# A change to a kernel

A Trainium2 kernel in raw Bass. Each change is traced through the code before it is run; then its result is given, and at the end why.

## The inputs

From the reference program:

~~~python
kernel_name = 'mk_hybrid_d1_jaxref_r8_a1f707'
~~~

The reference program's inputs, by name, type and shape:

~~~text
L0_attn_a_x: float32 [8, 512, 128]
L0_attn_a_Wq: float32 [128, 128]
L0_attn_a_Wk: float32 [128, 128]
L0_attn_a_Wv: float32 [128, 128]
L0_attn_a_g_scale: float32 []
L0_attn_b_Wq: float32 [128, 1024]
L0_attn_b_Wk: float32 [128, 1024]
L0_attn_b_Wv: float32 [128, 1024]
L0_attn_b_Wo: float32 [1024, 128]
L0_attn_b_rel_bias_table: float32 [32, 16]
L0_ffn_w_router: float32 [128, 8]
L0_ffn_w1: float32 [8, 128, 512]
L0_ffn_b1: float32 [8, 512]
L0_ffn_w2: float32 [8, 512, 128]
L0_ffn_b2: float32 [8, 128]
~~~

## The kernel

This version passes the check below. Parts that the changes do not touch are left out, as marked.

~~~python
import math
from contextlib import ExitStack
import numpy as np
import concourse.bass as bass
from concourse import mybir
F32 = mybir.dt.float32
F32R = mybir.dt.float32r
BF16 = mybir.dt.bfloat16
I32 = mybir.dt.int32
ALU = mybir.AluOpType
ACT = mybir.ActivationFunctionType
AX = mybir.AxisListType
P = 128
B, S, D = 8, 512, 128
TB = S // P
NT = B * TB
N_TOK = B * S
HEADS = 16
DA = D // HEADS
VW = 32
DH = 64
PAIRS = HEADS // 2
GROUPS = HEADS // 4
HID = 512
HC = HID // P
E_N, TOPK = 8, 2
# ... lines 27 to 34 left out
REL = 1024
WREL = S + (TB - 1) * P
class Signal:
    BASE = 1
    made = []
    def __init__(self, sem, per, primed=True):
        self.sem, self.per, self.base = sem, per, self.BASE if primed else 0
        if primed:
            Signal.made.append(self)
    def at(self, b, k):
        return self.base + b * self.per + k
# ... lines 46 to 48 left out
def wait(eng, signal, b, k):
    eng.wait_ge(signal.sem, signal.at(b, k))
class Chain:
    def __init__(self, eng, sem):
        self.eng, self.sem, self.n = eng, sem, 0
# ... lines 54 to 89 left out
def setup(nc, g, sem):
# ... lines 91 to 94 left out
    with ExitStack() as mem:
# ... lines 96 to 98 left out
        table = mem.enter_context(nc.sbuf_tensor("bias_table", [BUCKETS, HEADS], F32))
        rows = mem.enter_context(nc.sbuf_tensor("bias_rows", [HEADS, REL], F32))
        rows_ps = mem.enter_context(nc.psum_tensor("bias_rows_ps", [HEADS, REL], F32))
# ... lines 102 to 130 left out
        def _(pe):
            pe.wait_ge(table_in, 32)
            for q in range(2):
                last = nc.tensor.matmul(rows_ps[:, q * 512:q * 512 + 512], table[:, :],
# ... lines 135 to 152 left out
def attention_a(nc, g, sem):
    ctx = ExitStack()
    with ctx:
# ... lines 156 to 163 left out
        xT = sb("xT_a", [D, S])
# ... lines 165 to 188 left out
        o_ps = ps("o_ps", S)
# ... lines 190 to 194 left out
        xT_ready = Signal(sem("xT_ready_a"), 1)
        qk_ps = Signal(sem("qk_ps"), 1)
# ... lines 197 to 199 left out
        v_ready = Signal(sem("v_ready"), GROUPS)
# ... lines 201 to 204 left out
        rest_ready = Signal(sem("rest_ready"), 1)
# ... lines 206 to 209 left out
        NCH = 32
        AT_PE = [3, 7, 11, 17]
        AT_ACT = [5, 9, 13, 20, 23]
        s_ready = Signal(sem("s_ready"), NCH)
        p_ready = Signal(sem("p_ready"), NCH)
        av_done = Signal(sem("av_done"), 8)
# ... lines 216 to 218 left out
        res_done = Signal(sem("res_done_a"), 4)
# ... lines 220 to 222 left out
        def _(sp):
# ... lines 224 to 235 left out
                sp.sem_inc(g["passed_sp"], 1)
            def stacks(grp):
                r, heads = 3 * DA, slice(4 * grp, 4 * grp + 4)
                for m in range(3):
                    sp.dma_start(k_stack[m * r:(m + 1) * r, heads, :],
                                 k_dram[:, :, heads, :].rearrange("n d h t -> (n d) h t")).then_inc(stacks_in[grp].sem, 16)
                    sp.dma_start(q_stack[m * r:(m + 1) * r, heads, :],
                                 q_dram[m:m + 3, :, heads, :].rearrange("n d h t -> (n d) h t")).then_inc(stacks_in[grp].sem, 16)
# ... lines 244 to 246 left out
            with sp.Fori(0, B - 1) as b:
                for grp in range(GROUPS):
                    wait(sp, stacks_in[grp], b, 16 * 6)
                    sp.sem_inc(g["passed_sp"], 1)
                parts_to_dram(b + 1)
                for grp in range(GROUPS):
                    wait(sp, s_ready, b, 8 * grp + 8)
                    stacks(grp)
        @block.gpsimd
        def _(pool):
# ... lines 257 to 263 left out
            def move_v(grp):
                heads = slice(4 * grp, 4 * grp + 4)
                nc.gpsimd.tensor_copy(v_ext[:, :, heads, 0:DA], v_stage[:, :, heads, :]).then_inc(v_ready.sem, 1)
# ... lines 267 to 270 left out
            with pool.Fori(0, B - 1) as b:
                norm_pool(nc, pool, g, ln, lnb, b + 1)
                wait(pool, v_staged, b + 1, 1)
                for grp in range(GROUPS):
                    wait(pool, av_done, b, 2 * grp + 2)
                    pool.sem_inc(g["passed_pool"], 1)
                    move_v(grp)
        @block.scalar
        def _(act):
            act.wait_ge(w_ps, 1)
            nc.scalar.activation(w3[:, :], t_ps[:, 0:3 * D], ACT.Copy).then_inc(w_ready, 1)
            act.wait_ge(gs_step, 2)
            def prepare(b, stage):
                if stage == 0:
                    wait(act, xT_ps, b, 1)
                    nc.scalar.activation(xT[:, :], aux_ps[:, 0:S], ACT.Copy).then_inc(xT_ready.sem, 1)
                elif stage == 1:
                    wait(act, v_ps, b, 1)
                    wait(act, v_ready, 0, b * GROUPS)
                    nc.scalar.activation(v_stage[:, :, :, :],
                                         aux_ps[:, S:2 * S].rearrange("p (t h d) -> p t h d", t=TB, h=HEADS),
                                         ACT.Copy).then_inc(v_staged.sem, 1)
                elif stage == 2:
                    wait(act, qk_ps, b, 1)
                    nc.scalar.activation(squares[:, :], aux_ps[:, :], ACT.Square).then_inc(sq_ready.sem, 1)
                elif stage == 3:
                    wait(act, qkT_ps, b, 1)
                    wait(act, parts_out, 0, b * parts_out.per)
                    nc.scalar.activation(parts[:, 0, :, :], aux_ps[:, :].rearrange("p (n t) -> p n t", n=2),
                                         ACT.Copy).then_inc(hi_ready.sem, 1)
                else:
                    wait(act, rest_ready, b, 1)
                    nc.scalar.activation(parts[:, 1, :, :], rest[:, :].rearrange("p (n t) -> p n t", n=2),
                                         ACT.Copy).then_inc(mid_ready.sem, 1)
            def attend(b, more):
                for c in range(NCH):
                    q = c // 4
                    wait(act, s_ready, b, c + 1)
                    if c % 4 == 0:
                        if q >= 2:
                            wait(act, av_done, b, q - 1)
                        else:
                            wait(act, av_done, 0, b * 8)
# ... lines 314 to 323 left out
        def _(dve):
# ... lines 325 to 328 left out
            def prepare(b, stage):
# ... lines 330 to 332 left out
                elif stage == 1:
# ... lines 334 to 351 left out
                    nc.vector.tensor_tensor(qk_unit[:, :, :].rearrange("p t (n d) -> p (t n) d", d=DA),
                                            aux_ps[:, :].rearrange("p (n d) -> p n d", d=DA),
                                            inv_norms[:, :].unsqueeze(2).to_broadcast([P, TB * 2 * HEADS, DA]),
                                            ALU.mult).then_inc(unit_ready.sem, 1)
                else:
                    wait(dve, hi_ready, b, 1)
                    nc.vector.tensor_tensor(rest[:, :], aux_ps[:, :],
                                            parts[:, 0, :, :].rearrange("p n t -> p (n t)"),
                                            ALU.subtract).then_inc(rest_ready.sem, 1)
# ... lines 361 to 364 left out
            def attend(b, grp):
                wait(dve, av_done, b, 2 * grp + 2)
                nc.vector.tensor_copy(o_sb[:, :], o_ps[:, :]).then_inc(o_copied.sem, 1)
# ... lines 368 to 376 left out
                nc.vector.tensor_tensor(x_part, x_part, o_norm[:, :, :, :].rearrange("p t h d -> p t (h d)"),
                                        ALU.add).then_inc(res_done.sem, 1)
            for stage in range(3):
                prepare(0, stage)
            with dve.Fori(0, B - 1) as b:
# ... lines 382 to 388 left out
            for grp in range(GROUPS):
                attend(B - 1, grp)
        @block.tensor
        def _(pe):
            pe.wait_ge(w_in, 48)
            for n in range(3):
                last = nc.tensor.transpose(t_ps[:, n * P:(n + 1) * P], w_raw[:, n, :], g["ident"][:, :])
            last.then_inc(w_ps, 1)
            pe.wait_ge(w_ready, 1)
            def prepare(b, stage):
                if stage == 0:
                    wait(pe, ln.ready, b, TB)
                    wait(pe, lo_ready, 0, b)
                    for i in range(TB):
                        last = nc.tensor.transpose(aux_ps[:, i * P:(i + 1) * P], xn[:, i, :], g["ident"][:, :])
                    last.then_inc(xT_ps.sem, 1)
                elif stage == 1:
                    wait(pe, xT_ready, b, 1)
                    for i in range(TB):
                        last = nc.tensor.matmul(aux_ps[:, S + i * D:S + (i + 1) * D], xT[:, i * P:(i + 1) * P],
                                                w3[:, 2 * D:3 * D], start=True, stop=True)
                    last.then_inc(v_ps.sem, 1)
                elif stage == 2:
                    wait(pe, v_staged, b, 1)
                    for i in range(TB):
                        last = nc.tensor.matmul(aux_ps[:, i * 2 * D:(i + 1) * 2 * D], xT[:, i * P:(i + 1) * P],
                                                w3[:, 0:2 * D], start=True, stop=True)
                    last.then_inc(qk_ps.sem, 1)
                else:
                    wait(pe, unit_ready, b, 1)
                    for n in range(2):
                        for i in range(TB):
                            last = nc.tensor.transpose(aux_ps[:, n * S + i * P:n * S + (i + 1) * P],
                                                       qk_unit[:, i, n * D:(n + 1) * D], g["ident"][:, :])
                    last.then_inc(qkT_ps.sem, 1)
            def scores(b, c):
                q, hh = c // 4, c % 4
                grp, half = q // 2, q % 2
                head = grp * 4 + hh
                if c % 8 == 0:
                    wait(pe, stacks_in[grp], b, 16 * 6)
                if c >= 2:
                    wait(pe, p_ready, b, c - 1)
                for n in range(2):
                    kt = half * 2 + n
                    last = nc.tensor.matmul(score_ps[c % 2][:, n * S:(n + 1) * S],
                                            k_stack[:, head, kt * P:(kt + 1) * P], q_stack[:, head, :],
                                            start=True, stop=True)
                last.then_inc(s_ready.sem, 1)
            def values(b, q, part):
                grp, half, n = q // 2, q % 2, part // 2
                if part == 0:
                    wait(pe, p_ready, b, 4 * q + 4)
                    if half == 0:
                        wait(pe, v_ready, b, grp + 1)
                        if grp >= 1:
                            wait(pe, o_copied, b, grp)
                for hh in (2 * (part % 2), 2 * (part % 2) + 1):
                    last = nc.tensor.matmul(o_ps[hh * VW:(hh + 1) * VW, :],
                                            v_ext[:, half * 2 + n, grp * 4 + hh, :],
                                            probs[q % 2][:, hh, n * S:(n + 1) * S],
                                            start=(half == 0 and n == 0), stop=(half == 1 and n == 1),
                                            skip_group_check=True)
                if part == 3:
                    last.then_inc(av_done.sem, 1)
            def to_tokens(b, grp):
# ... lines 455 to 459 left out
                for i in range(TB):
                    last = nc.tensor.transpose(t_ps[:, i * P:(i + 1) * P], o_sb[:, i * P:(i + 1) * P],
                                               g["ident"][:, :])
                last.then_inc(oT_ps.sem, 1)
            def attend(b, more):
                for q in range(9):
                    if q >= 3 and q % 2 == 1:
                        to_tokens(b, (q - 3) // 2)
                    for part in range(4):
                        if q < 8:
                            scores(b, 4 * q + part)
                        if q >= 1:
                            values(b, q - 1, part)
                        if more and 4 * q + part in AT_PE:
                            prepare(b + 1, AT_PE.index(4 * q + part))
# ... lines 475 to 477 left out
            with pe.Fori(0, B - 1) as b:
                attend(b, True)
            attend(B - 1, False)
def route(nc, g, sem, f):
    ctx = ExitStack()
    with ctx:
# ... lines 484 to 491 left out
        xT = sb("xT", [D, S])
# ... lines 493 to 499 left out
        before = [wide("before0"), wide("before1")]
# ... lines 501 to 513 left out
        xT_ps, xT_ready = Signal(sem(f"xT_ps_r{f}"), 1), Signal(sem(f"xT_ready_r{f}"), 1)
# ... lines 515 to 527 left out
        def _(act):
            with act.Fori(0, B) as b:
                wait(act, xT_ps, b, 1)
                nc.scalar.activation(xT[:, :], T_ps[:, :], ACT.Copy).then_inc(xT_ready.sem, 1)
                for k in range(TOPK):
                    nc.scalar.activation(rows[k][:, bass.ds(b * TB, TB), 0:D], xn[:, :, :],
                                         ACT.Copy).then_inc(rows_ready.sem, 1)
                wait(act, l_ps, b, 1)
                nc.scalar.activation(logits[:, bass.ds(b * TB, TB), :],
                                     L_ps[:, :].rearrange("p (t e) -> p t e", e=E_N),
                                     ACT.Copy).then_inc(l_ready.sem, 1)
# ... lines 539 to 541 left out
        def _(pe):
            pe.wait_ge(w_in, 16)
            with pe.Fori(0, B) as b:
                wait(pe, ln.ready, b, TB)
                wait(pe, xT_ready, 0, b)
                for i in range(TB):
                    last = nc.tensor.transpose(T_ps[:, i * P:(i + 1) * P], xn[:, i, :], g["ident"][:, :])
                last.then_inc(xT_ps.sem, 1)
                wait(pe, xT_ready, b, 1)
                wait(pe, l_ready, 0, b)
                for i in range(TB):
                    last = nc.tensor.matmul(L_ps[:, i * E_N:(i + 1) * E_N], xT[:, i * P:(i + 1) * P],
                                            w_router[:, :], start=True, stop=True)
                last.then_inc(l_ps.sem, 1)
# ... lines 556 to 558 left out
            nc.tensor.matmul(C_ps[:, :], g["ones"][:, :], before[1][:, :, :].rearrange("p t e -> p (t e)"),
                             start=False, stop=True).then_inc(cnt_ps, 1)
        @block.vector
        def _(dve):
            with dve.Fori(0, B) as b:
# ... lines 564 to 573 left out
            wait(dve, l_ready, 0, B)
# ... lines 575 to 577 left out
            for values, m, oh in ((ex, m1, oh1), (ex2, m2, oh2)):
                ch.link(V.tensor_reduce(m[:, :], values[:, :, :], AX.X, ALU.max))
                ch.link(V.tensor_tensor(eq[:, :, :], values[:, :, :], over_e(m), ALU.is_equal))
# ... lines 581 to 583 left out
                if values is ex:
# ... lines 585 to 587 left out
            ch.step(V.memset(before[0][:, 0:1, :], 0.0))
            ch.link(V.tensor_copy(before[0][:, 1:NT, :], chosen[:, 0:NT - 1, :]))
            src = 0
            for sh in (1, 2, 4, 8, 16):
                a, c = before[src], before[1 - src]
# ... lines 593 to 601 left out
            for k, m in enumerate((m1, m2)):
# ... lines 603 to 605 left out
            for k, oh in enumerate((oh1, oh2)):
# ... lines 607 to 615 left out
        def _(pool):
# ... lines 617 to 622 left out
            with pool.Fori(0, B) as b:
# ... lines 624 to 631 left out
def experts(nc, g, sem, f):
    ctx = ExitStack()
    with ctx:
# ... lines 635 to 638 left out
        two = range(2)
# ... lines 640 to 652 left out
        o_ps = [Signal(sem(f"o_ps{f}{n}"), 1) for n in two]
# ... lines 654 to 661 left out
        def _(sp):
            prime(sp)
            with sp.Fori(0, E_N // 2) as pair:
                for n in two:
# ... lines 666 to 670 left out
                    sp.dma_start(b1[n][:, :], g["b1"].rearrange("e (c p) -> e p c", p=P)[e], allow_slow_non_contiguous=True).then_inc(loaded[n].sem, 16)
                    sp.dma_start(b2[n][:, :], g["b2"][e].unsqueeze(0).to_broadcast([P, D])).then_inc(loaded[n].sem, 16)
        @block.tensor
        def _(pe):
            with pe.Fori(0, E_N // 2) as pair:
                for n in two:
# ... lines 677 to 679 left out
                    for c in range(CT):
                        last = nc.tensor.transpose(T_ps[:, c * P:(c + 1) * P], rows[n][:, c, 0:D], g["ident"][:, :])
                    last.then_inc(rT_ps.sem, 1)
# ... lines 683 to 689 left out
                    for c in range(CT):
                        for m in range(HC):
                            last = nc.tensor.matmul(O_ps[n][:, c * D:(c + 1) * D], hT[:, m, c * P:(c + 1) * P],
                                                    w2[n][:, m, :], start=(m == 0), stop=(m == HC - 1))
                    last.then_inc(o_ps[n].sem, 1)
        @block.scalar
        def _(act):
            with act.Fori(0, E_N // 2) as pair:
                for n in two:
                    e = pair * 2 + n
                    wait(act, rT_ps, e, 1)
                    nc.scalar.activation(rT[:, :], T_ps[:, 0:CAP], ACT.Copy).then_inc(rT_ready.sem, 1)
                    wait(act, o_ps[1 - n], 0, pair + n)
# ... lines 703 to 707 left out
        def _(dve):
            with dve.Fori(0, E_N // 2) as pair:
                for n in two:
                    wait(dve, freed[n], 0, pair)
                    wait(dve, o_ps[n], pair, 1)
# ... lines 713 to 719 left out
        def _(pool):
            for e in range(E_N):
# ... lines 722 to 728 left out
                if e >= 1:
                    pool.wait_ge(sent[1 - n], 16 * CT * ((e + 1) // 2))
                    pool.sem_inc(freed[1 - n].sem, 1)
            pool.wait_ge(sent[1], 16 * CT * (E_N // 2))
def combine(nc, g, sem, f, last):
    with ExitStack() as ctx:
# ... lines 735 to 737 left out
        y_d = g["y_pairs"][f].rearrange("(b t p k) d -> b p t k d", b=B, t=TB, k=TOPK)
        @block.sync
        def _(sp):
            for b in range(B):
# ... lines 742 to 746 left out
        def _(dve):
            for b in range(B):
# ... lines 749 to 754 left out
        def _(act):
            if last:
                for b in range(B):
# ... lines 758 to 760 left out
                act.wait_ge(x_out, 16 * B)
def attention_b(nc, g, sem):
    ctx = ExitStack()
    with ctx:
# ... lines 765 to 768 left out
        two = range(2)
# ... lines 770 to 773 left out
        xT = sb("xT_b", [D, S])
        wq = sb("wq", [D, HEADS * DH])
        wk = sb("wk", [D, HEADS * DH])
        wv = sb("wv", [D, HEADS * DH])
        wo = sb("wo", [P, PAIRS, D])
        bias = sb("bias", [P, HEADS, WREL])
        v = sb("v_b", [P, TB, HEADS * DH])
        q_both = [[sb(f"q_both{n}{s}", [P, S], F32R) for s in two] for n in two]
        k_high = [[sb(f"k_high{n}{s}", [P, S], F32R) for s in two] for n in two]
        k_rest = [[sb(f"k_rest{n}{s}", [P, S], F32R) for s in two] for n in two]
        q_rest = [sb(f"q_rest{n}", [P, S], F32R) for n in two]
# ... lines 785 to 789 left out
        inv = [sb(f"inv{n}", [P, 2, TB]) for n in two]
        inv_row = [sb(f"inv_row{n}", [P, S]) for n in two]
        pT = [sb(f"pT{n}", [P, TB, S]) for n in two]
        ctxT = sb("ctxT", [P, PAIRS, S])
        s_ps = [ps(f"s_ps{n}", S) for n in two]
        p_ps = [ps(f"p_ps{n}", S) for n in two]
        o_ps = ps("o_psb", S)
        q_ps = [ps(f"q_ps{n}", S) for n in two]
        y_ps = ps("y_ps", S)
        w_in, bias_in = sem("wb_in"), sem("bias_in")
# ... lines 800 to 822 stand in the diff
            for dst, name in ((wq, "b_Wq"), (wk, "b_Wk"), (wv, "b_Wv")):
                sp.dma_start(dst[:, :], g[name]).then_inc(w_in, 16)
            sp.dma_start(wo[:, :, :], g["b_Wo"].rearrange("(n p) d -> p n d", p=P)).then_inc(w_in, 16)
            flat = g["bias_skew"].rearrange("h p r -> h (p r)")
            for h in range(HEADS):
                row = flat[h, P - 1:P - 1 + P * (REL - 1)].rearrange("(p r) -> p r", r=REL - 1)[:, 0:WREL]
# ... lines 829 to 851 stand in the diff
            def inverse_rows(b, n):
# ... lines 853 to 859 stand in the diff
                    wait(pool, ctx_ready, b, n - 1)
                else:
# ... lines 862 to 916 stand in the diff
                else:
                    wait(pe, biased_ready, 0, b * NQ)
                q_i = q_both[n % 2][s][:, i * P:(i + 1) * P]
                nc.tensor.matmul(s_ps[c % 2][:, :], q_i, k_high[n % 2][s][:, :], start=True, stop=False)
                nc.tensor.matmul(s_ps[c % 2][:, :], q_i, k_rest[n % 2][s][:, :], start=False, stop=True).then_inc(s_ready.sem, 1)
            def turn(b, h, kt):
                c = h * TB + kt
                if kt == 0:
                    wait(pe, p_ready, b, (h + 1) * TB)
                if c >= 2:
                    wait(pe, pT_ready, b, c - 1)
                else:
                    wait(pe, pT_ready, 0, b * NQ)
                for i in range(TB):
# ... lines 931 to 985 stand in the diff
                wait(act, xT_ps, b, 1)
                nc.scalar.activation(xT[:, :], y_ps[:, :], ACT.Copy).then_inc(xT_ready.sem, 1)
# ... lines 988 to 1009 stand in the diff
                        else:
                            wait(act, inv_ready, 0, b * PAIRS)
                nc.scalar.activation(probs[h % 2][:, i, :], biased[c % 2][:, :], ACT.Exp,
                                     bias=neg_top[h % 2][:, i:i + 1],
                                     accum_out=sums[(h // 2) % 2][:, h % 2, i:i + 1]).then_inc(p_ready.sem, 1)
# ... lines 1015 to 1074 stand in the diff
                    wait(dve, p_ready, b, c - 1)
                else:
                    wait(dve, p_ready, 0, b * NQ)
                wait(dve, s_ready, b, c + 1)
                dve.sem_inc(g["passed"], 1)
                off = (TB - 1 - i) * P
                nc.vector.tensor_tensor_reduce(out=biased[c % 2][:, :], in0=s_ps[c % 2][:, :],
                                               in1=bias[:, h, off:off + S], scale=1.0, scalar=-3.0e38,
                                               op0=ALU.add, op1=ALU.max,
                                               accum_out=top[h % 2][:, i:i + 1]).then_inc(biased_ready.sem, 1)
                wait(dve, biased_ready, b, c + 1)
                nc.vector.tensor_scalar(neg_top[h % 2][:, i:i + 1], top[h % 2][:, i:i + 1], -1.0, None,
                                        ALU.mult).then_inc(neg_ready.sem, 1)
            def invert(b, n):
                wait(dve, p_ready, b, (2 * n + 2) * TB)
                nc.vector.reciprocal(inv[n % 2][:, :, :], sums[n % 2][:, :, :]).then_inc(inv_ready.sem, 1)
            def finish(b, n):
# ... lines 1092 to 1125 stand in the diff
        def sem(name):
            return ctx.enter_context(nc.semaphore(name))
        def sb(name, shape, dt=F32):
            return ctx.enter_context(nc.sbuf_tensor(name, shape, dt))
        g["x_res"] = sb("x_res", [P, NT, D])
        g["ident"] = sb("ident", [P, P])
        g["ones"] = sb("ones_sq", [P, P])
        g["upper"] = sb("upper", [P, P])
        g["neg_half"] = sb("neg_half", [P, 8])
        g["scratch"] = sb("const_flag", [P, 1])
        g["consts_ready"] = sem("consts_ready")
        g["passed"] = sem("passed")
        g["passed_sp"] = sem("passed_sp")
        g["passed_pool"] = sem("passed_pool")
        g["bias_skew"] = nc.dram_tensor("bias_skew", (HEADS, P, REL), F32, kind="Internal").ap()
        g["q_parts"] = nc.dram_tensor("q_parts", (5, DA, HEADS, S), BF16, kind="Internal").ap()
        g["k_parts"] = nc.dram_tensor("k_parts", (3, DA, HEADS, S), BF16, kind="Internal").ap()
        g["inv_rows"] = nc.dram_tensor("inv_rows", (PAIRS, 2, TB, P), F32, kind="Internal").ap()
# ... lines 1144 to 1166 left out
def kernel(**inputs):
# ... lines 1168 to 1180 left out
    g["out"] = nc.dram_tensor("out_0", (B, S, D), F32, kind="ExternalOutput").ap()
# ... lines 1182 to 1184 left out
~~~

## The check

Each version is built for the chip and then run in the instruction-level simulator with its race detector on. The run must end, and the outputs must be finite and agree with the reference within bounds. A version can fail by a data race, a semaphore race, a deadlock, NaN or inf, wrong values, a read of memory that it has not written, or a refusal by the build. The simulator fills memory that was never written with NaN and refuses most reads of bytes that still belong to an earlier tile.

## Change 1, to the kernel above

~~~diff
--- before.py
+++ after.py
@@ -800,23 +800,33 @@
         xT_ps, xT_ready = Signal(sem("xT_ps_b"), 1), Signal(sem("xT_ready_b"), 1)
         v_ps, v_ready = Signal(sem("v_ps_b"), 2 * TB), Signal(sem("v_ready_b"), 2 * TB)
         qk_ps = Signal(sem("qk_ps_b"), 2 * PAIRS)
-        high_ready = Signal(sem("high_ready"), 4 * PAIRS)
-        rest_ready = Signal(sem("rest_ready_b"), 3 * PAIRS)
+        high_ready = Signal(sem("high_ready"), 2 * PAIRS)
+        rest_ready = Signal(sem("rest_ready_b"), 5 * PAIRS)
         halves_in = [Signal(sem(f"halves_in{n}"), 16 * 6 * PAIRS // 2) for n in two]
         NQ = HEADS * TB
         s_ready, biased_ready = Signal(sem("s_ready_b"), NQ), Signal(sem("biased_ready"), NQ)
         neg_ready = Signal(sem("neg_ready"), NQ)
         p_ready = Signal(sem("p_ready_b"), NQ)
         pT_ps, pT_ready = Signal(sem("pT_ps"), NQ), Signal(sem("pT_ready"), NQ)
-        av_done = Signal(sem("av_done_b"), PAIRS)
+        av_done = Signal(sem("av_done_b"), TB * PAIRS)
         inv_ready = Signal(sem("inv_ready"), PAIRS)
         inv_out = Signal(sem("inv_out"), 16 * PAIRS, primed=False)
         inv_in = Signal(sem("inv_in"), 32 * PAIRS, primed=False)
         ctx_ready = Signal(sem("ctx_ready"), PAIRS)
         y_done, res_done = Signal(sem("y_done_b"), 1), Signal(sem("res_done_b"), 1)
         block = ctx.enter_context(nc.Block())
+        def place(b, h, more):
+            if h < 0 or (h >= HEADS and not more):
+                return None
+            return (b, h) if h < HEADS else (b + 1, h - HEADS)
+        def pair_at(b, n, more):
+            if n < 0 or (n >= PAIRS and not more):
+                return None
+            return (b, n) if n < PAIRS else (b + 1, n - PAIRS)
         def other(s):
             return slice((1 - s) * DH, (2 - s) * DH)
+        def own(s):
+            return slice(s * DH, (s + 1) * DH)
         @block.sync
         def _(sp):
             prime(sp)
@@ -829,23 +839,29 @@
                 sp.dma_start(bias[:, h, :], row).then_inc(bias_in, 16)
             def halves(b, n):
                 m = n % 2
-                wait(sp, rest_ready, b, 3 * n + 1)
+                wait(sp, rest_ready, b, 5 * n + 2)
                 sp.sem_inc(g["passed_sp"], 1)
                 for s in two:
-                    own = other(1 - s)
-                    sp.dma_start(q_both[m][s][other(s), :].bitcast(F32), q_rest[m][own, :].bitcast(F32)).then_inc(halves_in[m].sem, 16)
-                wait(sp, rest_ready, b, 3 * n + 3)
+                    sp.dma_start(q_both[m][s][other(s), :].bitcast(F32),
+                                 q_rest[m][own(s), :].bitcast(F32)).then_inc(halves_in[m].sem, 16)
+                wait(sp, rest_ready, b, 5 * n + 4)
                 sp.sem_inc(g["passed_sp"], 1)
                 for s in two:
-                    own = other(1 - s)
-                    for t in (k_high, k_rest):
-                        sp.dma_start(t[m][s][other(s), :].bitcast(F32), t[m][s][own, :].bitcast(F32)).then_inc(halves_in[m].sem, 16)
-            halves(0, 0)
+                    sp.dma_start(k_high[m][s][other(s), :].bitcast(F32),
+                                 k_high[m][s][own(s), :].bitcast(F32)).then_inc(halves_in[m].sem, 16)
+                wait(sp, rest_ready, b, 5 * n + 5)
+                sp.sem_inc(g["passed_sp"], 1)
+                for s in two:
+                    sp.dma_start(k_rest[m][s][other(s), :].bitcast(F32),
+                                 k_rest[m][s][own(s), :].bitcast(F32)).then_inc(halves_in[m].sem, 16)
+            for n in range(3):
+                halves(0, n)
             with sp.Fori(0, B - 1) as b:
-                for n in range(1, PAIRS):
+                for n in range(3, PAIRS):
                     halves(b, n)
-                halves(b + 1, 0)
-            for n in range(1, PAIRS):
+                for n in range(3):
+                    halves(b + 1, n)
+            for n in range(3, PAIRS):
                 halves(B - 1, n)
         @block.gpsimd
         def _(pool):
@@ -853,7 +869,8 @@
                 wait(pool, inv_ready, b, n + 1)
                 pool.sem_inc(g["passed_pool"], 1)
                 row = g["inv_rows"][n]
-                pool.dma_start(row.rearrange("s t p -> p s t"), inv[n % 2][:, :, :], allow_slow_non_contiguous=True).then_inc(inv_out.sem, 16)
+                pool.dma_start(row.rearrange("s t p -> p s t"), inv[n % 2][:, :, :],
+                               allow_slow_non_contiguous=True).then_inc(inv_out.sem, 16)
                 wait(pool, inv_out, b, 16 * (n + 1))
                 pool.sem_inc(g["passed_pool"], 1)
                 if n >= 2:
@@ -862,55 +879,49 @@
                     wait(pool, ctx_ready, 0, b * PAIRS)
                 pool.sem_inc(g["passed_pool"], 1)
                 for s in two:
-                    pool.dma_start(inv_row[n % 2][s * DH:(s + 1) * DH, :],
+                    pool.dma_start(inv_row[n % 2][own(s), :],
                                    row[s].rearrange("t p -> (t p)").unsqueeze(0).to_broadcast([DH, S])).then_inc(inv_in.sem, 16)
             norm_pool(nc, pool, g, ln, lnb, 0)
+            inverse_rows(0, 0)
             with pool.Fori(0, B - 1) as b:
-                for n in range(PAIRS):
+                for n in range(1, PAIRS):
                     inverse_rows(b, n)
-                    if n == 0:
+                    if n == 3:
                         norm_pool(nc, pool, g, ln, lnb, b + 1)
-            for n in range(PAIRS):
+                inverse_rows(b + 1, 0)
+            for n in range(1, PAIRS):
                 inverse_rows(B - 1, n)
         @block.tensor
         def _(pe):
             pe.wait_ge(w_in, 64)
-            def rows_T(b, done):
+            def rows_T(b, first=False):
                 wait(pe, ln.ready, b, TB)
-                wait(pe, res_done, 0, done)
+                if not first:
+                    wait(pe, v_ready, b - 1, 2 * TB)
                 for i in range(TB):
                     last = nc.tensor.transpose(y_ps[:, i * P:(i + 1) * P], xn[:, i, :], g["ident"][:, :])
                 last.then_inc(xT_ps.sem, 1)
-            def make_v(b, m, first=False):
-                if m == 0 and not first:
-                    wait(pe, rest_ready, b - 1, 3 * PAIRS - 2)
-                elif m == 1 and not first:
-                    wait(pe, rest_ready, b - 1, 3 * PAIRS)
-                elif m == TB and not first:
-                    wait(pe, rest_ready, b, 1)
-                elif m == TB + 1 and not first:
-                    wait(pe, rest_ready, b, 3)
-                elif m >= 2:
-                    wait(pe, v_ready, b, m - 1)
+            def make_v(b, m):
+                if m == 0:
+                    wait(pe, xT_ready, b, 1)
+                elif m == TB:
+                    wait(pe, res_done, 0, b)
+                    wait(pe, v_ready, b, m)
+                else:
+                    wait(pe, v_ready, b, m)
                 i, half = m % TB, m // TB
-                nc.tensor.matmul(q_ps[m % 2][:, :], xT[:, i * P:(i + 1) * P], wv[:, half * S:(half + 1) * S],
+                nc.tensor.matmul(y_ps[:, :], xT[:, i * P:(i + 1) * P], wv[:, half * S:(half + 1) * S],
                                  start=True, stop=True).then_inc(v_ps.sem, 1)
-            def project(b, n, first=False):
-                for part, w in enumerate((wq, wk)):
-                    if n == 0 and not first:
-                        wait(pe, v_ready, b, TB - 1 + part)
-                    elif n <= 1:
-                        wait(pe, v_ready, b, 2 * TB - 1 + part)
-                        if n == 1:
-                            wait(pe, rest_ready, b, 1 + 2 * part)
-                    else:
-                        wait(pe, rest_ready, b, 3 * (n - 1) + 1 + 2 * part)
-                    nc.tensor.matmul(q_ps[part][:, :], w[:, n * P:(n + 1) * P], xT[:, :],
-                                     start=True, stop=True).then_inc(qk_ps.sem, 1)
+            def project(b, n, part, first=False):
+                if n >= 1:
+                    wait(pe, rest_ready, b, 5 * (n - 1) + 2 + 2 * part)
+                elif not first:
+                    wait(pe, rest_ready, b - 1, 5 * (PAIRS - 1) + 2 + 2 * part)
+                nc.tensor.matmul(q_ps[part][:, :], (wq, wk)[part][:, n * P:(n + 1) * P], xT[:, :],
+                                 start=True, stop=True).then_inc(qk_ps.sem, 1)
             def scores(b, h, i):
                 n, s, c = h // 2, h % 2, h * TB + i
                 if i == 0 and s == 0:
-                    wait(pe, high_ready, b, 4 * n + 4)
                     wait(pe, halves_in[n % 2], b, 16 * 6 * (n // 2 + 1))
                 if c >= 2:
                     wait(pe, biased_ready, b, c - 1)
@@ -931,55 +942,69 @@
                     last = nc.tensor.transpose(p_ps[c % 2][:, i * P:(i + 1) * P],
                                                probs[h % 2][:, i, kt * P:(kt + 1) * P], g["ident"][:, :])
                 last.then_inc(pT_ps.sem, 1)
-            def values(b, n):
-                wait(pe, pT_ready, b, (2 * n + 2) * TB)
-                if n >= 1:
-                    wait(pe, ctx_ready, b, n)
-                for kt in range(TB):
-                    for s in two:
-                        h = 2 * n + s
-                        last = nc.tensor.matmul(o_ps[s * DH:(s + 1) * DH, :], v[:, kt, h * DH:(h + 1) * DH],
-                                                pT[s][:, kt, :], start=(kt == 0), stop=(kt == TB - 1),
-                                                skip_group_check=True)
+            def values(b, n, kt):
+                if kt == 0:
+                    if n >= 1:
+                        wait(pe, ctx_ready, b, n)
+                    else:
+                        wait(pe, ctx_ready, 0, b * PAIRS)
+                wait(pe, pT_ready, b, (2 * n + 1) * TB + kt + 1)
+                if n % (PAIRS // 2) == 0 and kt == 0:
+                    wait(pe, v_ready, b, TB if n == 0 else 2 * TB)
+                for s in two:
+                    h = 2 * n + s
+                    last = nc.tensor.matmul(o_ps[s * DH:(s + 1) * DH, :], v[:, kt, h * DH:(h + 1) * DH],
+                                            pT[s][:, kt, :], start=(kt == 0), stop=(kt == TB - 1),
+                                            skip_group_check=True)
                 last.then_inc(av_done.sem, 1)
-            def batch(b, more):
-                for h in range(HEADS + 1):
+            def output(b, j, more):
+                if j == 0:
+                    wait(pe, ctx_ready, b, PAIRS)
+                    if more:
+                        wait(pe, v_ready, b + 1, TB)
+                    else:
+                        wait(pe, v_ready, b, 2 * TB)
+                i = j // 2
+                for n in range(PAIRS // 2 * (j % 2), PAIRS // 2 * (j % 2 + 1)):
+                    last = nc.tensor.matmul(y_ps[:, i * D:(i + 1) * D], ctxT[:, n, i * P:(i + 1) * P], wo[:, n, :],
+                                            start=(n == 0), stop=(n == PAIRS - 1))
+                if j == 2 * TB - 1:
+                    last.then_inc(y_done.sem, 1)
+            v_first = {(12, 1): 0, (12, 3): 1, (13, 1): 2, (14, 1): 3}
+            v_second = {(5, 1): 4, (5, 3): 5, (6, 1): 6, (6, 3): 7}
+            def stream(b, heads, more):
+                for h in heads:
                     for i in range(TB):
-                        if h < HEADS:
-                            scores(b, h, i)
-                        if i == 0 and h % 2 == 1 and h >= 3:
-                            values(b, (h - 3) // 2)
-                        if h >= 1:
-                            turn(b, h - 1, i)
-                        if i == 1 and h % 2 == 0:
-                            if h // 2 + 1 < PAIRS:
-                                project(b, h // 2 + 1)
-                            elif h == HEADS - 2 and more:
-                                project(b + 1, 0)
-                        if i == 3 and h == 12 and more:
-                            rows_T(b + 1, b)
-                        if h == 13 and more:
-                            if i == 0:
-                                wait(pe, xT_ready, b + 1, 1)
-                            make_v(b + 1, i)
-                values(b, PAIRS - 1)
-                if more:
-                    for m in range(TB, 2 * TB):
-                        make_v(b + 1, m)
-                wait(pe, ctx_ready, b, PAIRS)
-                for i in range(TB):
-                    for n in range(PAIRS):
-                        last = nc.tensor.matmul(y_ps[:, i * D:(i + 1) * D], ctxT[:, n, i * P:(i + 1) * P], wo[:, n, :],
-                                                start=(n == 0), stop=(n == PAIRS - 1))
-                last.then_inc(y_done.sem, 1)
-            rows_T(0, 0)
-            wait(pe, xT_ready, 0, 1)
-            for m in range(2 * TB):
-                make_v(0, m, first=True)
-            project(0, 0, first=True)
+                        at = place(b, h, more)
+                        if at:
+                            scores(*at, i)
+                        at = place(b, h - 1, more)
+                        if at:
+                            turn(*at, i)
+                        at = pair_at(b, (h - 2) // 2 if i >= 2 and h % 2 == 0 else (h - 3) // 2 if i < 2 and h % 2 == 1 else -1, more)
+                        if at:
+                            values(*at, (i + 2) % TB)
+                        at = pair_at(b, (h + 3) // 2, more)
+                        if at and h % 2 == 1 and i >= 2:
+                            project(*at, i - 2)
+                        if (h, i) == (11, 3) and more:
+                            rows_T(b + 1)
+                        if (h, i) in v_first and more:
+                            make_v(b + 1, v_first[h, i])
+                        if (h, i) in v_second:
+                            make_v(b, v_second[h, i])
+                        if h >= HEADS + 2:
+                            output(b, (h - HEADS - 2) * TB + i, more)
+            rows_T(0, first=True)
+            for m in range(TB):
+                make_v(0, m)
+            for n in two:
+                for part in two:
+                    project(0, n, part, first=True)
+            stream(0, range(4), True)
             with pe.Fori(0, B - 1) as b:
-                batch(b, True)
-            batch(B - 1, False)
+                stream(b, range(4, HEADS + 4), True)
+            stream(B - 1, range(4, HEADS + 4), False)
         @block.scalar
         def _(act):
             def copy_xT(b):
@@ -988,22 +1013,26 @@
             def copy_v(b, m):
                 wait(act, v_ps, b, m + 1)
                 i, half = m % TB, m // TB
-                nc.scalar.activation(v[:, i, half * S:(half + 1) * S], q_ps[m % 2][:, :], ACT.Copy).then_inc(v_ready.sem, 1)
-            def high(b, n, before):
-                wait(act, s_ready, *before)
-                wait(act, qk_ps, b, 2 * n + 1)
-                for s in two:
-                    nc.scalar.activation(q_both[n % 2][s][:, :], q_ps[0][:, :], ACT.Copy,
+                nc.scalar.activation(v[:, i, half * S:(half + 1) * S], y_ps[:, :], ACT.Copy).then_inc(v_ready.sem, 1)
+            def high(b, n, part, first=False):
+                if part == 0 and n >= 1 or not first:
+                    wait(act, s_ready, b, (2 * n - 2) * TB)
+                wait(act, qk_ps, b, 2 * n + part + 1)
+                if part == 0:
+                    nc.scalar.activation(q_both[n % 2][0][:, :], q_ps[0][:, :], ACT.Copy,
                                          scale=1.0 / math.sqrt(DH)).then_inc(high_ready.sem, 1)
-                wait(act, qk_ps, b, 2 * n + 2)
-                for s in two:
-                    nc.scalar.activation(k_high[n % 2][s][:, :], q_ps[1][:, :], ACT.Copy).then_inc(high_ready.sem, 1)
-            def exps(b, h, i):
+                else:
+                    nc.scalar.activation(k_high[n % 2][0][:, :], q_ps[1][:, :], ACT.Copy).then_inc(high_ready.sem, 1)
+            def exps(b, h, i, first):
                 c = h * TB + i
                 wait(act, neg_ready, b, c + 1)
                 if i == 0:
                     if h >= 2:
                         wait(act, pT_ps, b, (h - 1) * TB)
+                    elif h == 1:
+                        wait(act, pT_ps, 0, b * NQ)
+                    elif not first:
+                        wait(act, pT_ps, b, -TB)
                     if h % 2 == 0:
                         if h >= 4:
                             wait(act, inv_ready, b, h // 2 - 1)
@@ -1015,60 +1044,69 @@
             def copy_pT(b, h, kt):
                 c = h * TB + kt
                 wait(act, pT_ps, b, c + 1)
-                if kt == 0:
+                if h % 2 == 0:
                     if h >= 2:
-                        wait(act, av_done, b, h // 2)
-                    else:
-                        wait(act, av_done, 0, b * PAIRS)
+                        wait(act, av_done, b, TB * (h // 2 - 1) + kt + 1)
+                    elif kt == 0:
+                        wait(act, av_done, 0, b * PAIRS * TB)
                 nc.scalar.activation(pT[h % 2][:, kt, :], p_ps[c % 2][:, :], ACT.Copy).then_inc(pT_ready.sem, 1)
-            def batch(b, more):
-                for h in range(HEADS + 1):
+            v_first = {(12, 2): 0, (13, 0): 1, (13, 2): 2, (14, 2): 3}
+            v_second = {(5, 2): 4, (6, 0): 5, (6, 2): 6, (7, 0): 7}
+            def stream(b, heads, more, first=False):
+                for h in heads:
                     for i in range(TB):
-                        if h < HEADS:
-                            exps(b, h, i)
-                        if h >= 1:
-                            copy_pT(b, h - 1, i)
-                        if i == 2 and h % 2 == 0:
-                            n = h // 2 + 1
-                            if n < PAIRS:
-                                high(b, n, (b, (2 * n - 2) * TB) if n >= 2 else (0, b * NQ))
-                            elif h == HEADS - 2 and more:
-                                high(b + 1, 0, (b, 14 * TB))
-                        if h == 13 and more:
-                            if i == 0:
-                                copy_xT(b + 1)
-                                wait(act, av_done, b, PAIRS // 2)
-                            else:
-                                copy_v(b + 1, i - 1)
-                            if i == 3:
-                                copy_v(b + 1, 3)
-                if more:
-                    wait(act, av_done, b, PAIRS)
-                    for m in range(TB, 2 * TB):
-                        copy_v(b + 1, m)
+                        at = pair_at(b, (h + 2) // 2, more)
+                        if at and h % 2 == 0 and i == 0:
+                            high(*at, 0)
+                        now = place(b, h, more)
+                        if now:
+                            exps(*now, i, first)
+                        if at and h % 2 == 0 and i == 0:
+                            high(*at, 1)
+                        now = place(b, h - 1, more)
+                        if now:
+                            copy_pT(*now, i)
+                        if (h, i) == (12, 0) and more:
+                            copy_xT(b + 1)
+                        if (h, i) in v_first and more:
+                            if v_first[h, i] == 0:
+                                wait(act, av_done, b, TB * PAIRS // 2)
+                            copy_v(b + 1, v_first[h, i])
+                        if (h, i) in v_second:
+                            copy_v(b, v_second[h, i])
             copy_xT(0)
-            for m in range(2 * TB):
+            for m in range(TB):
                 copy_v(0, m)
-            high(0, 0, (0, 0))
+            for part in two:
+                high(0, 0, part, first=True)
+            stream(0, range(4), True, first=True)
             with act.Fori(0, B - 1) as b:
-                batch(b, True)
-            batch(B - 1, False)
+                stream(b, range(4, HEADS + 4), True)
+            stream(B - 1, range(4, HEADS + 4), False)
         @block.vector
         def _(dve):
             dve.wait_ge(bias_in, 16 * HEADS)
             def norm(b):
                 norm_vector(nc, dve, g, ln, lnb, b, lambda i: xn[:, i, :], lambda: wait(dve, xT_ps, 0, b))
-            def rests(b, n, before):
+            def rest_q(b, n):
                 m = n % 2
-                wait(dve, high_ready, b, 4 * n + 2)
-                wait(dve, halves_in[m], *before)
+                wait(dve, high_ready, b, 2 * n + 1)
+                wait(dve, halves_in[m], b, 16 * 6 * (n // 2))
+                nc.vector.tensor_copy(q_both[m][1][:, :], q_both[m][0][:, :]).then_inc(rest_ready.sem, 1)
                 nc.vector.scalar_tensor_tensor(out=q_rest[m][:, :], in0=q_ps[0][:, :], scalar=1.0 / math.sqrt(DH),
                                                in1=q_both[m][0][:, :].bitcast(F32), op0=ALU.mult,
                                                op1=ALU.subtract).then_inc(rest_ready.sem, 1)
-                wait(dve, high_ready, b, 4 * n + 4)
-                for s in two:
-                    nc.vector.tensor_tensor(k_rest[m][s][:, :], q_ps[1][:, :], k_high[m][s][:, :].bitcast(F32),
+            def rest_k(b, n, j):
+                m = n % 2
+                if j == 0:
+                    wait(dve, high_ready, b, 2 * n + 2)
+                    nc.vector.tensor_copy(k_high[m][1][:, :], k_high[m][0][:, :]).then_inc(rest_ready.sem, 1)
+                elif j == 1:
+                    nc.vector.tensor_tensor(k_rest[m][0][:, :], q_ps[1][:, :], k_high[m][0][:, :].bitcast(F32),
                                             ALU.subtract).then_inc(rest_ready.sem, 1)
+                else:
+                    wait(dve, rest_ready, b, 5 * n + 4)
+                    nc.vector.tensor_copy(k_rest[m][1][:, :], k_rest[m][0][:, :]).then_inc(rest_ready.sem, 1)
             def largest(b, h, i):
                 c = h * TB + i
                 if c >= 2:
@@ -1092,34 +1130,42 @@
                 wait(dve, inv_in, b, 32 * (n + 1))
                 if n == 0:
                     wait(dve, y_done, 0, b)
-                wait(dve, av_done, b, n + 1)
+                wait(dve, av_done, b, TB * (n + 1))
                 nc.vector.tensor_tensor(ctxT[:, n, :], o_ps[:, :], inv_row[n % 2][:, :], ALU.mult).then_inc(ctx_ready.sem, 1)
-            def batch(b, more):
-                for h in range(HEADS):
-                    for i in range(TB):
-                        largest(b, h, i)
-                        if i == 0 and h % 2 == 0 and h >= 2:
-                            invert(b, h // 2 - 1)
-                        if i == 1 and h % 2 == 1 and h >= 3:
-                            finish(b, (h - 3) // 2)
-                        if i == 3 and h % 2 == 0:
-                            n = h // 2 + 1
-                            if n < PAIRS:
-                                rests(b, n, (b, 16 * 6 * ((n - 2) // 2 + 1)) if n >= 2 else (0, b * halves_in[1].per))
-                            elif h == HEADS - 2 and more:
-                                rests(b + 1, 0, (b, halves_in[0].per))
-                    if h == 3 and more:
-                        norm(b + 1)
-                invert(b, PAIRS - 1)
-                finish(b, PAIRS - 1)
+            def residual(b):
                 wait(dve, y_done, b, 1)
                 x_b = x_res[:, bass.ds(b * TB, TB), :]
                 nc.vector.tensor_tensor(x_b, x_b, y_ps[:, :].rearrange("p (t d) -> p t d", d=D), ALU.add).then_inc(res_done.sem, 1)
+            def stream(b, heads, more):
+                for h in heads:
+                    for i in range(TB):
+                        at = place(b, h, more)
+                        if at:
+                            largest(*at, i)
+                        at = pair_at(b, (h + 2) // 2, more)
+                        if at and h % 2 == 0:
+                            if i == 0:
+                                rest_q(*at)
+                            else:
+                                rest_k(*at, i - 1)
+                        at = pair_at(b, (h - 2) // 2, more)
+                        if at and h % 2 == 0 and i == 0:
+                            invert(*at)
+                        if (h, i) == (HEADS + 3, 3):
+                            residual(b)
+                        at = pair_at(b, (h - 3) // 2, more)
+                        if at and h % 2 == 1 and i == 3:
+                            finish(*at)
+                        if (h, i) == (8, 3) and more:
+                            norm(b + 1)
             norm(0)
-            rests(0, 0, (0, 0))
+            rest_q(0, 0)
+            for j in range(3):
+                rest_k(0, 0, j)
+            stream(0, range(4), True)
             with dve.Fori(0, B - 1) as b:
-                batch(b, True)
-            batch(B - 1, False)
+                stream(b, range(4, HEADS + 4), True)
+            stream(B - 1, range(4, HEADS + 4), False)
 def build(nc, g):
     ctx = ExitStack()
     with ctx:
~~~

### Trace

1. Hunks in order.
 - Signals: `high_ready` 2 per pair, `rest_ready` 5 per pair, `av_done` 4 per pair. Helpers `place`, `pair_at`, `own` are added.
 - SP: three stages of `halves` copies, and pairs 0–2 run ahead.
 - Pool: `inverse_rows(b, 0)` runs ahead, and `norm_pool` moves to n == 3.
 - PE: `make_v` writes `y_ps` instead of `q_ps`. `project` is split by part, `values` by kt, `output` by half. `stream` runs heads 0–3 first, then 4–19.
 - ACT: one copy per q/k, new `probs` and `pT` waits, v copies moved.
 - DVE: the second copies become `tensor_copy`; `residual` and `stream` are new.

2. Counts. `rest_q` posts 2 (copy, q_rest). `rest_k` posts 3 (k_high copy, k_rest0, k_rest1). Sum 5. `high` posts 2. `values` posts 4 per pair. `halves` issues 2+2+2 DMAs = 96, and 4 pairs make 384, the `per` of `halves_in`. All agree.

3. Stream cover. The prologue is h 0..3 of batch 0. Iteration b is h 4..15 of b and 16..19 mapped to b+1, heads 0..3. The last stream drops h ≥ 16. DVE rests: pair 0 in the prologue, pair 1 at h=0, pair 2 at h=2, pair 3 at h=4, then (b+1, 0..2) at h=14, 16, 18. SP has the same order: 0–2, then 3–7, then next 0–2. Inverts: pair 0 at h=2, pair 7 at h=16, (b+1, 0) at h=18; Pool matches.

4. Is `q_both`/`k_high` overwritten too early? `high(b, n, 0)` waits `s_ready (2n-2)*TB`. For n=2 that is 8, heads 0–1, which is pair 0. For (b+1, 0) it is (b+1, -8), which is 56 scores of b, through pair 6. For (b+1, 1) it is all 64. Those are the same-slot readers, and PE took the halves before them. The prologue `high(0,1)` wait is met at once, and slot 1 is fresh.

5. Halves copies. The q DMA starts at 5n+2, after the DVE copy and q_rest have read `q_both[m][0]`. k_high goes at 5n+4, after k_rest0 has read it. k_rest goes at 5n+5, after its copy, which itself waits 5n+4. Could pair n+2's increments meet pair n's wait? `rest_q(n+2)` first waits 96*((n+2)//2), pair n complete. It also protects `q_rest` and the `[m][1]` buffers.

6. The wait on `high_ready` is gone from `scores`. `halves_in` full implies `rest_ready` 5n+5, which implies both `high` writes and both DVE copies. Covered.

7. `q_ps`. `project(n, 0)` waits 5(n-1)+2, when ACT and DVE have read bank q. Part 1 waits 5(n-1)+4, after k_rest0, the last reader of `q_ps[1]`. n=0 waits on pair 7 of b-1 (37, 39). DVE reads only after `high_ready`, so ACT and DVE never share the bank.

8. `y_ps` has five users.
 - `rows_T(b+1)` waits `v_ready(b, 8)`.
 - `make_v` m=0 waits `xT_ready`; others wait `v_ready(b, m)`, and m=4 adds `res_done(0, b)`, residual of b-1.
 - `output(b)` j=0 waits `v_ready(b+1, 4)` or, at the end, `v_ready(b, 8)`.
 Each overwrite follows the last reader. Groups for i run one after another (n 0–3, then 4–7), so a `start` that clears the bank's bits finds earlier groups closed.

9. `xT`. `copy_xT(b+1)` follows `rows_T` at (11,3). `project(b,7,1)` is at h=11, i=3, placed before it on PE; matmuls complete in order, so `xT_ps` covers that reader and `make_v(b, 4..7)`. `project(b+1,0)` at h=13 comes after `xT_ready` is waited at (12,1).

10. `v`. The first-half copy for b+1 waits `av_done(b, 16)`, pairs 0–3. The second-half copy for b at h=5 follows `copy_pT(b,0,0)`, which waited for all 32 of b-1. `values` waits `v_ready` 4 at n=0 and 8 at n=4.

11. `pT` and `probs`. Even h waits `av_done(b, 4(h//2-1)+kt+1)`, the matching kt of the previous pair; odd h inherits it on the same queue. h=0 waits for all of the last batch. `exps` waits: h=0 on `pT_ps(b,-4)` (turn of head 14), h=1 on turn 15, h≥2 on head h-2. Each is the right slot.

12. Does h=17 deadlock? ACT at (17,0) waits for `values(b,7,3)`, on PE at (17,1). Before it PE needs c=5: `biased_ready` 4 from DVE h=16; turn c=0 needs `p_ready` 4, and c=1 has `pT_ready(0, b*NQ)`; `values(7,2..3)` need copies from ACT h=16. All come before the blocked copy. No cycle.

13. Does h=16 deadlock? `exps(b+1,0,0)` waits for `inv_ready` 8 of b, posted by DVE at (16,0) after `rest_q(b+1,1)`. That needs `high(…,0)`, which ACT places before `exps`. `invert(b,7)` needs only head 15. `high` part 1 comes after `exps`, and DVE asks for it at i=1. Closed.

14. `values(n, 0)` at (2n+2, 2) needs `finish(n-1)`, DVE at (2n+1, 3), which needs `values(n-1,3)`, PE at (2n+1, 1). Fine. `inv_in`: `finish(n)` waits for it before `invert(n+1)` lets Pool issue more, also across batches (h=17 before 18). `inverse_rows` 0 and 1 wait for all `ctx_ready` of the last batch, so `inv_row` is free.

15. End of batch. `output` j=0 waits `ctx_ready(b, 8)`, set at DVE (17,3). `residual` at (19,3) waits `y_done`; PE's (19,3) needs `rest_ready(b+1, 14)` from h=18 and `pT_ready` 10 from ACT (19,1). `finish(b+1,0)` comes after `residual` and waits `y_done(0, b+1)`, so `ctxT` is not overwritten early.

16. Norm. DVE at (8,3) and Pool after `inverse_rows(b,3)`, released by `invert` at (8,0). The helper bodies are left out. `rows_T` at (11,3) follows. `xn` waits `xT_ps(0, b+1)`, the previous transposes.

17. Operands. `tensor_copy` on F32R in SBUF, both sides [128, 512], is legal as far as the Trainium skill states. Values are already rounded, so the copy keeps them. No new space is used.

18. Weighing. No race, cycle or wrong count was found. The riskiest new access is `copy_pT(b+1,0,0)` at h=17 against `values(b,7,0)`; `wait(act, av_done, 0, b * PAIRS * TB)` closes it without a cycle. The remaining risk lies in builder treatment of F32R copies and in the unseen norm helpers. A pass is the forecast.

Verdict before the run: it passes the check (chance of passing: 85 in 100).

### Result

The version passed the check.

## Why change 1 passed

A near version failed with a data race:

~~~text
RaceCondition: Single-core race (core 0)
READ(k_rest00) without proper synchronization with prior op WRITE(k_rest00) which is DVE instruction #563, but this READ is only synchronized with DVE instructions through #559.
Prior Instruction I-5652 : DVE TensorTensor out=[dt.float32r@k_rest00_set:[[512, 128], [1, 512]]] in=[dt.float32@q_ps1_set:[[512, 128], [1, 512]], dt.float32@k_high00_set:[[512, 128], [1, 512]]] op=AluOpType.subtract  update:S[rest_ready_b]++1
Current Instruction I-5653 : DVE TensorCopy out=[dt.float32r@k_rest01_set:[[512, 128], [1, 512]]] in=[dt.float32r@k_rest00_set:[[512, 128], [1, 512]]]  update:S[rest_ready_b]++1
~~~

From that version to this one (the hunks that bear on the fault; 7 others are left out):

~~~diff
--- before.py
+++ after.py
@@ -1104,4 +1106,5 @@
                                             ALU.subtract).then_inc(rest_ready.sem, 1)
                 else:
+                    wait(dve, rest_ready, b, 5 * n + 4)
                     nc.vector.tensor_copy(k_rest[m][1][:, :], k_rest[m][0][:, :]).then_inc(rest_ready.sem, 1)
             def largest(b, h, i):
~~~

The place that could most easily break is new same-engine traffic on DVE. `rest_k` with j == 1 writes `k_rest[m][0]` with a `tensor_tensor`, and j == 2 copies it into `k_rest[m][1]`. The queue alone does not make that read safe. The line that keeps it right is `wait(dve, rest_ready, b, 5 * n + 4)`. The increments per pair are two from `rest_q`, then the `k_high` copy, then the subtract, so 5n+4 is reached only when the subtract has completed.

The near version lacked just that wait before the copy. Its message names exactly this pair: I-5652, DVE TensorTensor into `k_rest00`, is DVE instruction #563. I-5653, the TensorCopy out of `k_rest00`, was synchronized only through #559.

That this same-engine read needs a wait is shown by the message. The Trainium skill's VectorE page says the same of the chip: the DRAIN does not make a same-engine read-after-write safe. With no semaphore, a `tensor_copy` saw the last columns just written stale. No chip run of this kernel is shown.

The other new copies, of `q_both[m][0]` and `k_high[m][0]`, read what ACT wrote, and `high_ready` at 2n+1 and 2n+2 orders them.

The trace in hindsight. The forecast was right. Step 5 decided it, in half a sentence: the `k_rest` copy "itself waits 5n+4". That is the wait the near version lacked. Step 18 named another access as the riskiest, `copy_pT(b+1,0,0)`; its no-cycle argument in step 12 recounts correctly.

Step 8 is false in "five users": six functions touch `y_ps`, namely `rows_T`, `make_v`, `output`, `copy_xT`, `copy_v` and `residual`. The orderings it lists hold.

Step 16 rested on the left-out norm helpers, and step 17 on silence about F32R copies. The pass settles both for the build and the simulator, not for a chip.

To carry over. When a change derives a second buffer by a DVE copy from one that DVE has just written, look for a semaphore wait that covers the producer, such as one whose count includes the producer's own increment, or for an explicit drain; queue order is not enough.
